# A change to a kernel

A Trainium2 kernel in raw Bass. Each change is traced through the code before it is run; then its result is given, and at the end why.

## The inputs

The reference program's inputs, by name, type and shape:

~~~text
dense_ctx: float32 [512, 16]
ids: int32 [512, 39]
tbl_0: float32 [12500, 16]
tbl_1: float32 [12500, 16]
tbl_2: float32 [1000, 16]
tbl_3: float32 [12500, 16]
tbl_4: float32 [1000, 16]
tbl_5: float32 [125000, 16]
tbl_6: float32 [12500, 16]
tbl_7: float32 [1250, 16]
tbl_8: float32 [1250, 16]
tbl_9: float32 [12500, 16]
tbl_10: float32 [1250, 16]
tbl_11: float32 [125000, 16]
tbl_12: float32 [12500, 16]
tbl_13: float32 [1000, 16]
tbl_14: float32 [1250, 16]
tbl_15: float32 [1250, 16]
tbl_16: float32 [1250, 16]
tbl_17: float32 [12500, 16]
tbl_18: float32 [12500, 16]
tbl_19: float32 [125000, 16]
tbl_20: float32 [125000, 16]
tbl_21: float32 [1000, 16]
tbl_22: float32 [12500, 16]
tbl_23: float32 [12500, 16]
tbl_24: float32 [1000, 16]
tbl_25: float32 [1000, 16]
tbl_26: float32 [1250, 16]
tbl_27: float32 [125000, 16]
tbl_28: float32 [1250, 16]
tbl_29: float32 [1000, 16]
tbl_30: float32 [1250, 16]
tbl_31: float32 [1250, 16]
tbl_32: float32 [1250, 16]
tbl_33: float32 [1250, 16]
tbl_34: float32 [1000, 16]
tbl_35: float32 [125000, 16]
tbl_36: float32 [1000, 16]
tbl_37: float32 [1000, 16]
tbl_38: float32 [125000, 16]
W_top1: float32 [208, 512]
b_top1: float32 [512]
W_top2: float32 [512, 256]
b_top2: float32 [256]
W_top3: float32 [256, 1]
L0_rec_W0: float32 [1521, 128]
L0_rec_W1: float32 [2496, 128]
~~~

## The kernel

This version passes the check below.

~~~python
from contextlib import ExitStack
import numpy as np
import concourse.bass as bass
from concourse import mybir
ALU = mybir.AluOpType
ACT = mybir.ActivationFunctionType
AX = mybir.AxisListType
F32 = mybir.dt.float32
F32R = mybir.dt.float32r
I32 = mybir.dt.int32
U32 = mybir.dt.uint32
P = 128
B = 512
F = 39
D = 16
HALF = 64
CB = 32
N = CB * D
CHUNKS = B // CB
SETS = 3
GP = SETS * F
SLOTS = -(-CB // SETS)
GW = SLOTS * D
SET_ROWS = [SLOTS, SLOTS, CB - 2 * SLOTS]
OFFSETS = F // 2 + 1
T0 = -(-OFFSETS // SETS)
T1 = -(-F // 2)
TILES = T0 + T1
LO = 64
XR = LO + F
DENSE = 16
M1, M2 = 512, 256
KINDS0 = "VWVW"
KINDS1 = "WPVPVPVPVPW"
GROUPS0 = [[t for t in (2 * g, 2 * g + 1) if t < T0] for g in range(len(KINDS0))]
GROUPS1 = [[T0 + 2 * g, T0 + 2 * g + 1] for g in range(len(KINDS1) - 2)] + [[TILES - 2], [TILES - 1]]
STEP = len(KINDS1) + len(KINDS0)
RING = 6
PAIRS = 3
SPREAD_AHEAD = 5
GATHER_AT = [s * STEP // SLOTS for s in range(SLOTS)]
TURN = 4
EVICT1_AT = 2
EVICT0_AT = 5
REDUCE1_AT = 2
REDUCE0_AT = 6
HI_AT = 4
LO_AT = 4
MULT_AHEAD = 3
class Spot:
    def __init__(self, layer, chunk, parity, k, index, bases, before):
        self.layer, self.chunk, self.parity, self.k = layer, chunk, parity, k
        self.kind = (KINDS0, KINDS1)[layer][k]
        self.tiles = (GROUPS0, GROUPS1)[layer][k]
        self.last = k == len((KINDS0, KINDS1)[layer]) - 1
        self.ring = index % RING
        self.pair = index % PAIRS
        self.rows = GP if layer == 0 else P
        self.first = isinstance(chunk, int) and chunk == 0
        self.late = isinstance(chunk, int) and chunk >= CHUNKS - 2
        self.final = isinstance(chunk, int) and chunk == CHUNKS - 1
        self.bases, self.upto = bases, before
    def count(self, kinds="WVP"):
        return sum(self.upto[x] for x in kinds) + sum(self.bases[x] for x in kinds)
def segment(groups, bases, start):
    seen, out = {"W": 0, "V": 0, "P": 0}, []
    for index, (layer, chunk, parity, k) in enumerate(groups, start):
        seen[(KINDS0, KINDS1)[layer][k]] += 1
        out.append(Spot(layer, chunk, parity, k, index, bases, dict(seen)))
    return out
def layer_groups(layer, chunk, parity):
    return [(layer, chunk, parity, k) for k in range(len((KINDS0, KINDS1)[layer]))]
def prologue():
    return segment(layer_groups(0, 0, 0) + layer_groups(0, 1, 1), {x: 0 for x in "WVP"}, 0)
def body(j):
    bases = {x: 2 * KINDS0.count(x) + j * (KINDS0 + KINDS1).count(x) for x in "WVP"}
    return segment(layer_groups(1, j, 0) + layer_groups(0, j + 2, 0)
                   + layer_groups(1, j + 1, 1) + layer_groups(0, j + 3, 1), bases, 2 * len(KINDS0))
def tail():
    bases = {x: 2 * KINDS0.count(x) + (CHUNKS - 2) * (KINDS0 + KINDS1).count(x) for x in "WVP"}
    return segment(layer_groups(1, CHUNKS - 2, 0) + layer_groups(1, CHUNKS - 1, 1), bases, 2 * len(KINDS0))
def head():
    return prologue() + body(0)[:TURN]
def turn(j):
    return body(j)[TURN:] + body(j + 2)[:TURN]
def rest():
    return tail()[TURN:]
def build(nc, ids, base, table, select, w0a, w0b, w1, wt1, bt1, wt2, bt2, wt3, dense, out):
    assert (2 * STEP) % RING == 0 and (2 * STEP) % PAIRS == 0
    with ExitStack() as ctx:
        def sb(name, shape, dt=F32):
            return ctx.enter_context(nc.sbuf_tensor(name, shape, dt))
        def sem(name):
            return ctx.enter_context(nc.semaphore(name))
        ids_sb = sb("ids_sb", [GP, CHUNKS * SLOTS], I32)
        base_sb = sb("base_sb", [GP, 1])
        rows_sb = sb("rows_sb", [GP, CHUNKS * SLOTS], U32)
        rows_now = sb("rows_now", [GP, 2, SLOTS], U32)
        found = sb("found", [GP, 2, GW])
        x_parts = sb("x_parts", [XR, CHUNKS * N], F32R)
        x_three = sb("x_three", [GP, 2, N])
        select_sb = sb("select_sb", [XR, TILES, P], F32R)
        w_sum = sb("w_sum", [P, TILES, P])
        w_hi = sb("w_hi", [P, TILES, P], F32R)
        w_lo = sb("w_lo", [P, TILES, P], F32R)
        z = sb("z", [P, RING, 2, N])
        staging = z[:, :, :, :].rearrange("p r a n -> p (r a n)")
        select_in = staging[0:XR, 0:TILES * P]
        w0b_sb = staging[0:GP, TILES * P:(TILES + T0) * P].rearrange("p (t m) -> p t m", m=P)
        z_hi = sb("z_hi", [P, RING, 2, N], F32R)
        z_lo = sb("z_lo", [P, RING, 2, N], F32R)
        h = sb("h", [P, 2, N])
        direct = sb("direct", [HALF, N])
        cur1 = sb("cur1", [P, N])
        feat_a = sb("feat_a", [P, B])
        feat_b = sb("feat_b", [HALF + DENSE, B])
        wt1a_sb = sb("wt1a_sb", [P, M1])
        wt1b_sb = sb("wt1b_sb", [HALF + DENSE, M1])
        wt2_sb = sb("wt2_sb", [P, M1 // P, M2])
        wt3_sb = sb("wt3_sb", [P, M2 // P])
        bt1_sb = sb("bt1_sb", [P, M1 // P])
        bt2_sb = sb("bt2_sb", [P, M2 // P])
        y_sb = sb("y_sb", [1, B])
        spread = ctx.enter_context(nc.psum_tensor("spread", [P, PAIRS, 2, N], F32))
        acc0 = ctx.enter_context(nc.psum_tensor("acc0", [P, N], F32))
        acc1 = ctx.enter_context(nc.psum_tensor("acc1", [P, N], F32))
        hid1 = [z[:, m // 2, m % 2, :] for m in range(M1 // P)]
        hid2 = [z[:, 2, m, :] for m in range(M2 // P)]
        hid1_acc = [spread[:, m // 2, m % 2, :] for m in range(M1 // P)]
        hid2_acc = [spread[:, 2, m, :] for m in range(M2 // P)]
        ids_in = sem("ids_in")
        select_in_done = sem("select_in_done")
        w0_in = sem("w0_in")
        w1_in = sem("w1_in")
        mlp_in = sem("mlp_in")
        rows_ready = sem("rows_ready")
        rows_placed = sem("rows_placed")
        select_ready = sem("select_ready")
        wsum_ready = sem("wsum_ready")
        whi_ready = sem("whi_ready")
        wlo_ready = sem("wlo_ready")
        gathered = [sem("gathered_even"), sem("gathered_odd")]
        gap_cleared = sem("gap_cleared")
        x_hi_done = sem("x_hi_done")
        x_lo_done = sem("x_lo_done")
        flat_in = [sem("flat_even"), sem("flat_odd")]
        three_in = [sem("three_even"), sem("three_odd")]
        spread_done = sem("spread_done")
        mult_done = sem("mult_done")
        hi_done = sem("hi_done")
        lo_done = {"V": sem("lo_done_vector"), "P": sem("lo_done_pool")}
        contracted = sem("contracted")
        h_ready = sem("h_ready")
        evicted = sem("evicted")
        reduced = sem("reduced")
        hid1_done = sem("hid1_done")
        hid1_relu = sem("hid1_relu")
        hid2_done = sem("hid2_done")
        hid2_relu = sem("hid2_relu")
        y_done = sem("y_done")
        y_ready = sem("y_ready")
        out_done = sem("out_done")
        n_flat, n_three = SETS, SETS - 1
        def dma_total(chunk, parity, per_chunk):
            return 8 * per_chunk * (chunk - parity) + 16 * per_chunk
        def columns(chunk):
            return bass.ds(chunk * N, N)
        block = ctx.enter_context(nc.Block())
        @block.sync
        def _(sp):
            sp.dma_start(ids_sb[:, :], ids).then_inc(ids_in, 16)
            sp.dma_start(base_sb[:, :], base).then_inc(ids_in, 16)
            sp.dma_start(select_in, select).then_inc(select_in_done, 16)
            sp.dma_start(w_sum[:, T0:, :], w1).then_inc(w1_in, 16)
            for dst, src in ((wt1a_sb[:, :], wt1[HALF:HALF + P, :]),
                             (wt1b_sb[0:HALF, :], wt1[0:HALF, :]),
                             (wt1b_sb[HALF:, :], wt1[HALF + P:, :]),
                             (wt2_sb[:, :, :], wt2), (wt3_sb[:, :], wt3), (bt1_sb[:, :], bt1),
                             (bt2_sb[:, :], bt2), (feat_b[HALF:, :], dense)):
                sp.dma_start(dst, src).then_inc(mlp_in, 16)
            def lay_out(chunk, par):
                sp.wait_ge(gathered[par], dma_total(chunk, par, SLOTS))
                for s in range(SETS):
                    w = SET_ROWS[s] * D
                    sp.dma_start(x_three[0:F, par, s * GW:s * GW + w],
                                 found[F * s:F * s + F, par, 0:w]).then_inc(flat_in[par], 16)
                sp.wait_ge(flat_in[par], dma_total(chunk, par, n_flat))
                for copy in range(1, SETS):
                    sp.dma_start(x_three[F * copy:F * copy + F, par, :],
                                 x_three[0:F, par, :]).then_inc(three_in[par], 16)
            lay_out(0, 0)
            lay_out(1, 1)
            with sp.Fori(0, CHUNKS - 3, 2) as j:
                for par in (0, 1):
                    if par == 0:
                        sp.wait_ge(mult_done, len(KINDS0) + j * STEP)
                    else:
                        sp.wait_ge(mult_done, 2 * len(KINDS0) + j * STEP)
                    lay_out(j + 2 + par, par)
            sp.wait_ge(y_ready, 1)
            sp.dma_start(out, y_sb[:, :]).then_inc(out_done, 16)
            sp.wait_ge(out_done, 16)
        @block.gpsimd
        def _(pool):
            def place_rows(chunk, par):
                nc.gpsimd.tensor_copy(rows_now[:, par, :],
                                      rows_sb[:, bass.ds(chunk * SLOTS, SLOTS)]).then_inc(rows_placed, 1)
                pool.wait_ge(rows_placed, chunk + 1)
                pool.nop(nofuse=True)
            def gather(par, slots):
                for s in slots:
                    pool.indirect_dma_start(
                        out=found[:, par, s * D:s * D + D], out_offset=None, in_=table,
                        in_offset=bass.IndirectOffsetOnAxis(ap=rows_now[:, par, s:s + 1], axis=0)
                    ).then_inc(gathered[par], 16)
            def low_part(spot):
                r, n = spot.rows, len(spot.tiles)
                pool.wait_ge(hi_done, spot.count("VP"))
                nc.gpsimd.tensor_tensor(z_lo[0:r, spot.ring, 0:n], z[0:r, spot.ring, 0:n],
                                        z_hi[0:r, spot.ring, 0:n], ALU.subtract).then_inc(lo_done["P"], 1)
            pool.wait_ge(rows_ready, 1)
            place_rows(0, 0)
            gather(0, range(SLOTS))
            place_rows(1, 1)
            gather(1, range(SLOTS))
            pool.wait_ge(flat_in[0], dma_total(0, 0, n_flat))
            place_rows(2, 0)
            gather(0, range(SLOTS))
            with pool.Fori(0, CHUNKS - 5, 2) as j:
                for n, spot in enumerate(body(j)):
                    at, nxt = n % STEP, j + n // STEP + 3
                    par = 1 - n // STEP
                    if spot.kind == "P":
                        low_part(spot)
                    if at == 0:
                        pool.wait_ge(flat_in[par], dma_total(nxt - 2, par, n_flat))
                        place_rows(nxt, par)
                    gather(par, [s for s in range(SLOTS) if GATHER_AT[s] == at])
            for n, spot in enumerate(body(CHUNKS - 4) + tail()):
                if spot.kind == "P":
                    low_part(spot)
                if n == 0:
                    pool.wait_ge(flat_in[1], dma_total(CHUNKS - 3, 1, n_flat))
                    place_rows(CHUNKS - 1, 1)
                    gather(1, range(SLOTS))
        @block.scalar
        def _(act):
            act.dma_start(w_sum[0:GP, 0:T0, :], w0a).then_inc(w0_in, 16)
            act.dma_start(w0b_sb[:, :, :], w0b).then_inc(w0_in, 16)
            act.wait_ge(select_in_done, 16)
            nc.scalar.activation(select_sb[:, :, :].rearrange("p t m -> p (t m)"), select_in,
                                 ACT.Copy).then_inc(select_ready, 1)
            act.wait_ge(wsum_ready, 1)
            nc.scalar.activation(w_hi[0:GP, 0:T0, :], w_sum[0:GP, 0:T0, :], ACT.Copy).then_inc(whi_ready, 1)
            act.wait_ge(w1_in, 16)
            nc.scalar.activation(w_hi[:, T0:, :], w_sum[:, T0:, :], ACT.Copy).then_inc(whi_ready, 1)
            def x_hi(chunk, par):
                act.wait_ge(flat_in[par], dma_total(chunk, par, n_flat))
                nc.scalar.activation(x_parts[0:F, columns(chunk)], x_three[0:F, par, :],
                                     ACT.Copy).then_inc(x_hi_done, 1)
            def high_part(spot):
                act.wait_ge(mult_done, spot.count())
                r, n = spot.rows, len(spot.tiles)
                nc.scalar.activation(z_hi[0:r, spot.ring, 0:n], z[0:r, spot.ring, 0:n],
                                     ACT.Copy).then_inc(hi_done, 1)
            def evict0(chunk, par, groups_done, reduced_before):
                act.wait_ge(contracted, groups_done)
                nc.scalar.activation(h[0:HALF, par, :], acc0[0:HALF, :], ACT.Relu).then_inc(h_ready, 1)
                nc.scalar.activation(h[HALF:P, par, :], acc0[0:HALF, :], ACT.Relu).then_inc(h_ready, 1)
                if reduced_before is not None:
                    act.wait_ge(reduced, reduced_before)
                nc.scalar.activation(direct[:, :], acc0[HALF:P, :], ACT.Relu).then_inc(evicted, 1)
            def evict1(j, groups_done):
                act.wait_ge(contracted, groups_done)
                act.wait_ge(reduced, 2 * j + 1)
                nc.scalar.activation(cur1[:, :], acc1[:, :], ACT.Relu).then_inc(evicted, 1)
            def run(spots):
                for n, spot in enumerate(spots):
                    if spot.kind in "VP":
                        high_part(spot)
                    if spot.layer == 0:
                        continue
                    before = spot.count() - 1 - spot.k
                    if spot.k == HI_AT and not spot.late:
                        x_hi(spot.chunk + 2, spot.parity)
                    if spot.k == EVICT1_AT and not spot.first:
                        evict1(spot.chunk - 1, before if spot.final else before - len(KINDS0))
                    if spot.k == EVICT0_AT and not spot.final:
                        evict0(spot.chunk + 1, 1 - spot.parity, before, 2 * spot.chunk + 1)
            act.wait_ge(gap_cleared, 1)
            x_hi(0, 0)
            lead = len(prologue())
            run(head()[:2])
            x_hi(1, 1)
            run(head()[2:lead])
            evict0(0, 0, len(KINDS0), None)
            run(head()[lead:])
            with act.Fori(0, CHUNKS - 3, 2) as j:
                run(turn(j))
            run(rest())
            evict1(CHUNKS - 1, tail()[-1].count())
            act.wait_ge(mlp_in, 16 * 8)
            for m in range(M1 // P):
                act.wait_ge(hid1_done, m + 1)
                nc.scalar.activation(hid1[m], hid1_acc[m], ACT.Relu, bias=bt1_sb[:, m:m + 1]).then_inc(hid1_relu, 1)
            for m in range(M2 // P):
                act.wait_ge(hid2_done, m + 1)
                nc.scalar.activation(hid2[m], hid2_acc[m], ACT.Relu, bias=bt2_sb[:, m:m + 1]).then_inc(hid2_relu, 1)
            act.wait_ge(y_done, 1)
            nc.scalar.activation(y_sb[:, :], acc0[0:1, :], ACT.Copy).then_inc(y_ready, 1)
        @block.vector
        def _(dve):
            def x_lo(chunk, par):
                dve.wait_ge(x_hi_done, chunk + 1)
                nc.vector.tensor_tensor(x_parts[LO:XR, columns(chunk)], x_three[0:F, par, :],
                                        x_parts[0:F, columns(chunk)], ALU.subtract).then_inc(x_lo_done, 1)
            def multiply(spot, reuses=True):
                r, n = spot.rows, len(spot.tiles)
                if spot.k == 0 and spot.layer == 0:
                    dve.wait_ge(three_in[spot.parity], dma_total(spot.chunk, spot.parity, n_three))
                if spot.k == 0 and spot.layer == 1:
                    dve.wait_ge(h_ready, 2 * spot.chunk + 2)
                if reuses:
                    dve.wait_ge(contracted, spot.count() - RING)
                dve.wait_ge(spread_done, spot.count())
                with_ = x_three[:, spot.parity, :] if spot.layer == 0 else h[:, spot.parity, :]
                nc.vector.tensor_tensor(z[0:r, spot.ring, 0:n], spread[0:r, spot.pair, 0:n],
                                        spread_rows(with_, n), ALU.mult).then_inc(mult_done, 1)
            def spread_rows(ap, n):
                return ap.unsqueeze(1).to_broadcast([ap.shape[0], n, N])
            def low_part(spot):
                r, n = spot.rows, len(spot.tiles)
                dve.wait_ge(hi_done, spot.count("VP"))
                nc.vector.tensor_tensor(z_lo[0:r, spot.ring, 0:n], z[0:r, spot.ring, 0:n],
                                        z_hi[0:r, spot.ring, 0:n], ALU.subtract).then_inc(lo_done["V"], 1)
            def reduce0(chunk, item):
                dve.wait_ge(evicted, item)
                nc.vector.tensor_reduce(feat_b[0:HALF, bass.ds(chunk * CB, CB)],
                                        direct[:, :].rearrange("p (b d) -> p b d", d=D), AX.X,
                                        ALU.add).then_inc(reduced, 1)
            def reduce1(chunk, item):
                dve.wait_ge(evicted, item)
                nc.vector.tensor_reduce(feat_a[:, bass.ds(chunk * CB, CB)],
                                        cur1[:, :].rearrange("p (b d) -> p b d", d=D), AX.X,
                                        ALU.add).then_inc(reduced, 1)
            dve.wait_ge(ids_in, 32)
            nc.vector.tensor_scalar(rows_sb[:, :], ids_sb[:, :], base_sb[:, 0:1], None,
                                    ALU.add).then_inc(rows_ready, 1)
            nc.vector.memset(x_parts[LO // 2:LO, :].bitcast(F32), 0.0).then_inc(gap_cleared, 1)
            dve.wait_ge(w0_in, 32)
            nc.vector.tensor_tensor(w_sum[0:GP, 0:T0, :], w_sum[0:GP, 0:T0, :], w0b_sb[:, :, :],
                                    ALU.add).then_inc(wsum_ready, 1)
            for n, (r, t) in enumerate(((GP, slice(0, T0)), (P, slice(T0, TILES)))):
                dve.wait_ge(whi_ready, n + 1)
                nc.vector.tensor_tensor(w_lo[0:r, t, :], w_sum[0:r, t, :], w_hi[0:r, t, :],
                                        ALU.subtract).then_inc(wlo_ready, 1)
            def run(spots, after, n_before=None):
                for n, spot in enumerate(spots):
                    if n_before is not None and n_before + n + MULT_AHEAD == len(KINDS0):
                        x_lo(1, 1)
                    if n + MULT_AHEAD < len(spots + after):
                        multiply((spots + after)[n + MULT_AHEAD],
                                 reuses=n_before is None or n_before + n + MULT_AHEAD >= RING)
                    if spot.kind == "V":
                        low_part(spot)
                    if n_before is not None and n_before + n == len(prologue()):
                        reduce0(0, 1)
                    if spot.layer == 0:
                        continue
                    if spot.k == REDUCE1_AT and not spot.first:
                        reduce1(spot.chunk - 1, 2 * spot.chunk + 1)
                    if spot.k == REDUCE0_AT and not spot.final:
                        reduce0(spot.chunk + 1, 2 * spot.chunk + 2)
                    if spot.k == LO_AT and not spot.late:
                        x_lo(spot.chunk + 2, spot.parity)
            x_lo(0, 0)
            for n, spot in enumerate(head()[:MULT_AHEAD]):
                multiply(spot, reuses=False)
            run(head(), turn(0)[:MULT_AHEAD], 0)
            with dve.Fori(0, CHUNKS - 3, 2) as j:
                run(turn(j), turn(j + 2)[:MULT_AHEAD])
            run(rest(), [])
            reduce1(CHUNKS - 1, 2 * CHUNKS)
        @block.tensor
        def _(pe):
            def spread_x(spot, reuses=True):
                if spot.k == 0 and spot.layer == 0:
                    pe.wait_ge(x_lo_done, spot.chunk + 1)
                if reuses:
                    pe.wait_ge(mult_done, spot.count() - PAIRS)
                for a, t in enumerate(spot.tiles):
                    last = nc.tensor.matmul(spread[0:spot.rows, spot.pair, a, :], select_sb[:, t, 0:spot.rows],
                                            x_parts[:, columns(spot.chunk)], start=True, stop=True)
                last.then_inc(spread_done, 1)
            def contract(spot, reuses=True):
                r = spot.rows
                acc = acc1[:, :] if spot.layer else acc0[:, :]
                if spot.k == 0 and spot.layer == 0 and not reuses and spot.parity:
                    pe.wait_ge(evicted, 1)
                elif spot.k == 0 and reuses:
                    pe.wait_ge(evicted, 2 * spot.chunk + 1 if spot.layer else 2 * spot.chunk - 2)
                if spot.kind == "W":
                    pe.wait_ge(mult_done, spot.count())
                    passes = [(w_sum, z, a) for a in range(len(spot.tiles))]
                else:
                    pe.wait_ge(hi_done, spot.count("VP"))
                    passes = [(w, z_hi, a) for a in range(len(spot.tiles)) for w in (w_hi, w_lo)]
                    passes += [(w_hi, z_lo, a) for a in range(len(spot.tiles))]
                for n, (w, of, a) in enumerate(passes):
                    if of is z_lo and a == 0:
                        pe.wait_ge(lo_done[spot.kind], spot.count(spot.kind))
                    last = nc.tensor.matmul(acc, w[0:r, spot.tiles[a], :], of[0:r, spot.ring, a, :],
                                            start=(spot.k == 0 and n == 0),
                                            stop=(spot.last and n == len(passes) - 1))
                last.then_inc(contracted, 1)
            pe.wait_ge(select_ready, 1)
            first, start = prologue(), body(0)
            for n, spot in enumerate(first[:SPREAD_AHEAD]):
                spread_x(spot, reuses=n >= PAIRS)
            pe.wait_ge(wlo_ready, 2)
            for n, spot in enumerate(first):
                spread_x((first + start)[n + SPREAD_AHEAD])
                contract(spot, reuses=False)
            with pe.Fori(0, CHUNKS - 3, 2) as j:
                spots, after = body(j), body(j + 2)
                for n, spot in enumerate(spots):
                    spread_x((spots + after)[n + SPREAD_AHEAD])
                    contract(spot)
            last = tail()
            for n, spot in enumerate(last):
                if n + SPREAD_AHEAD < len(last):
                    spread_x(last[n + SPREAD_AHEAD])
                contract(spot)
            pe.wait_ge(mlp_in, 16 * 8)
            pe.wait_ge(reduced, 2 * CHUNKS)
            for m in range(M1 // P):
                cols = slice(m * P, m * P + P)
                nc.tensor.matmul(hid1_acc[m], wt1b_sb[:, cols], feat_b[:, :], start=True, stop=False)
                nc.tensor.matmul(hid1_acc[m], wt1a_sb[:, cols], feat_a[:, :], start=False,
                                 stop=True).then_inc(hid1_done, 1)
            for m in range(M2 // P):
                for k in range(M1 // P):
                    if m == 0:
                        pe.wait_ge(hid1_relu, k + 1)
                    last = nc.tensor.matmul(hid2_acc[m], wt2_sb[:, k, m * P:m * P + P], hid1[k],
                                            start=(k == 0), stop=(k == M1 // P - 1))
                last.then_inc(hid2_done, 1)
            for k in range(M2 // P):
                pe.wait_ge(hid2_relu, k + 1)
                last = nc.tensor.matmul(acc0[0:1, :], wt3_sb[:, k:k + 1], hid2[k],
                                        start=(k == 0), stop=(k == M2 // P - 1))
            last.then_inc(y_done, 1)
def layout(inputs):
    ids = np.ascontiguousarray(inputs["ids"]).astype(np.int32)
    tables = [np.ascontiguousarray(inputs[f"tbl_{f}"]) for f in range(F)]
    by_set = np.zeros((SETS, F, CHUNKS, SLOTS), np.int32)
    for s in range(SETS):
        w = SET_ROWS[s]
        rows = ids.reshape(CHUNKS, CB, F)[:, s * SLOTS:s * SLOTS + w]
        by_set[s, :, :, 0:w] = rows.transpose(2, 0, 1)
    starts = np.cumsum([0] + [t.shape[0] for t in tables])[:F].astype(np.float32)
    w0 = np.asarray(inputs["L0_rec_W0"]).reshape(F, F, P)
    w0a, w0b = np.zeros((2, GP, T0, P), np.float32)
    select = np.zeros((XR, TILES, P), np.float32)
    i = np.arange(F)
    for o in range(OFFSETS):
        t, a = divmod(o, SETS)
        j = (i + o) % F
        w0a[F * a + i, t] = w0[i, j]
        if o:
            w0b[F * a + i, t] = w0[j, i]
        for part in (0, LO):
            select[part + j, t, F * a + i] = 1.0
    w1 = np.zeros((T1 * 2, HALF, P), np.float32)
    w1[0:F] = np.asarray(inputs["L0_rec_W1"]).reshape(F, HALF, P)
    for n in range(F):
        for part in (0, LO):
            select[part + n, T0 + n // 2, HALF * (n % 2):HALF * (n % 2) + HALF] = 1.0
    return {
        "ids": by_set.reshape(GP, CHUNKS * SLOTS),
        "base": np.tile(starts, SETS).reshape(GP, 1),
        "table": np.concatenate(tables),
        "select": select.reshape(XR, TILES * P),
        "w0a": w0a,
        "w0b": w0b,
        "w1": np.ascontiguousarray(w1.reshape(T1, P, P).transpose(1, 0, 2)),
        "wt1": np.asarray(inputs["W_top1"]),
        "bt1": np.ascontiguousarray(np.asarray(inputs["b_top1"]).reshape(M1 // P, P).T),
        "wt2": np.ascontiguousarray(np.asarray(inputs["W_top2"]).reshape(M1 // P, P, M2).transpose(1, 0, 2)),
        "bt2": np.ascontiguousarray(np.asarray(inputs["b_top2"]).reshape(M2 // P, P).T),
        "wt3": np.ascontiguousarray(np.asarray(inputs["W_top3"]).reshape(M2 // P, P).T),
        "dense": np.ascontiguousarray(np.asarray(inputs["dense_ctx"]).T),
    }
def kernel(**inputs):
    import concourse.bacc as bacc
    from concourse.bass_utils import run_bass_kernel_spmd
    nc = bacc.Bacc("TRN2", target_bir_lowering=False, num_devices=1)
    arrays, args = {}, []
    for name, a in layout(inputs).items():
        arrays[f"in_{name}_dram"] = a
        args.append(nc.dram_tensor(f"in_{name}_dram", a.shape, mybir.dt.from_np(a.dtype), kind="ExternalInput").ap())
    args.append(nc.dram_tensor("out_0_dram", (1, B), F32, kind="ExternalOutput").ap())
    build(nc, *args)
    got = run_bass_kernel_spmd(nc, [arrays], core_ids=[0]).results[0]["out_0_dram"]
    return got.reshape(B, 1)
~~~

## The check

Each version is built for the chip and then run in the instruction-level simulator with its race detector on. The run must end, and the outputs must be finite and agree with the reference within bounds. A version can fail by a data race, a semaphore race, a deadlock, NaN or inf, wrong values, a read of memory that it has not written, or a refusal by the build. The simulator fills memory that was never written with NaN and refuses most reads of bytes that still belong to an earlier tile.

## Change 1, to the kernel above

~~~diff
--- before.py
+++ after.py
@@ -30,23 +30,23 @@
 XR = LO + F
 DENSE = 16
 M1, M2 = 512, 256
-KINDS0 = "VWVW"
-KINDS1 = "WPVPVPVPVPW"
+KINDS0 = "WWVW"
+KINDS1 = "WVPWPVPVPVV"
 GROUPS0 = [[t for t in (2 * g, 2 * g + 1) if t < T0] for g in range(len(KINDS0))]
 GROUPS1 = [[T0 + 2 * g, T0 + 2 * g + 1] for g in range(len(KINDS1) - 2)] + [[TILES - 2], [TILES - 1]]
 STEP = len(KINDS1) + len(KINDS0)
 RING = 6
 PAIRS = 3
 SPREAD_AHEAD = 5
-GATHER_AT = [s * STEP // SLOTS for s in range(SLOTS)]
+GATHER_AT = [0, 1, 2, 3, 4, 6, 8, 10, 11, 12, 13]
 TURN = 4
 EVICT1_AT = 2
 EVICT0_AT = 5
 REDUCE1_AT = 2
-REDUCE0_AT = 6
-HI_AT = 4
-LO_AT = 4
-MULT_AHEAD = 3
+REDUCE0_AT = 5
+HI_AT = 8
+LO_AT = 10
+MULT_AHEAD = 2
 class Spot:
     def __init__(self, layer, chunk, parity, k, index, bases, before):
         self.layer, self.chunk, self.parity, self.k = layer, chunk, parity, k
@@ -60,6 +60,8 @@
         self.late = isinstance(chunk, int) and chunk >= CHUNKS - 2
         self.final = isinstance(chunk, int) and chunk == CHUNKS - 1
         self.bases, self.upto = bases, before
+    def spreads(self):
+        return self.chunk * len(KINDS1) + self.k + 1
     def count(self, kinds="WVP"):
         return sum(self.upto[x] for x in kinds) + sum(self.bases[x] for x in kinds)
 def segment(groups, bases, start):
@@ -97,15 +99,17 @@
         rows_sb = sb("rows_sb", [GP, CHUNKS * SLOTS], U32)
         rows_now = sb("rows_now", [GP, 2, SLOTS], U32)
         found = sb("found", [GP, 2, GW])
-        x_parts = sb("x_parts", [XR, CHUNKS * N], F32R)
+        x_rows = nc.dram_tensor("x_rows", (2, 2 * F, N), F32, kind="Internal")
         x_three = sb("x_three", [GP, 2, N])
-        select_sb = sb("select_sb", [XR, TILES, P], F32R)
+        x_turned = sb("x_turned", [GP, 2, T0, N])
+        x_parts = sb("x_parts", [XR, 2, N], F32R)
+        select_sb = sb("select_sb", [XR, T1, P], F32R)
         w_sum = sb("w_sum", [P, TILES, P])
         w_hi = sb("w_hi", [P, TILES, P], F32R)
         w_lo = sb("w_lo", [P, TILES, P], F32R)
         z = sb("z", [P, RING, 2, N])
         staging = z[:, :, :, :].rearrange("p r a n -> p (r a n)")
-        select_in = staging[0:XR, 0:TILES * P]
+        select_in = staging[0:XR, 0:T1 * P]
         w0b_sb = staging[0:GP, TILES * P:(TILES + T0) * P].rearrange("p (t m) -> p t m", m=P)
         z_hi = sb("z_hi", [P, RING, 2, N], F32R)
         z_lo = sb("z_lo", [P, RING, 2, N], F32R)
@@ -139,12 +143,14 @@
         wsum_ready = sem("wsum_ready")
         whi_ready = sem("whi_ready")
         wlo_ready = sem("wlo_ready")
+        wlast_ready = sem("wlast_ready")
         gathered = [sem("gathered_even"), sem("gathered_odd")]
         gap_cleared = sem("gap_cleared")
         x_hi_done = sem("x_hi_done")
         x_lo_done = sem("x_lo_done")
-        flat_in = [sem("flat_even"), sem("flat_odd")]
-        three_in = [sem("three_even"), sem("three_odd")]
+        rows_out = [sem("rows_out_even"), sem("rows_out_odd")]
+        x_in = [sem("x_even"), sem("x_odd")]
+        x_rest_in = [sem("x_rest_even"), sem("x_rest_odd")]
         spread_done = sem("spread_done")
         mult_done = sem("mult_done")
         hi_done = sem("hi_done")
@@ -160,16 +166,13 @@
         y_done = sem("y_done")
         y_ready = sem("y_ready")
         out_done = sem("out_done")
-        n_flat, n_three = SETS, SETS - 1
+        n_rows, n_x, n_rest = SETS, 2 * SETS, SETS
         def dma_total(chunk, parity, per_chunk):
             return 8 * per_chunk * (chunk - parity) + 16 * per_chunk
-        def columns(chunk):
-            return bass.ds(chunk * N, N)
         block = ctx.enter_context(nc.Block())
         @block.sync
         def _(sp):
             sp.dma_start(ids_sb[:, :], ids).then_inc(ids_in, 16)
-            sp.dma_start(base_sb[:, :], base).then_inc(ids_in, 16)
             sp.dma_start(select_in, select).then_inc(select_in_done, 16)
             sp.dma_start(w_sum[:, T0:, :], w1).then_inc(w1_in, 16)
             for dst, src in ((wt1a_sb[:, :], wt1[HALF:HALF + P, :]),
@@ -182,20 +185,26 @@
                 sp.wait_ge(gathered[par], dma_total(chunk, par, SLOTS))
                 for s in range(SETS):
                     w = SET_ROWS[s] * D
-                    sp.dma_start(x_three[0:F, par, s * GW:s * GW + w],
-                                 found[F * s:F * s + F, par, 0:w]).then_inc(flat_in[par], 16)
-                sp.wait_ge(flat_in[par], dma_total(chunk, par, n_flat))
-                for copy in range(1, SETS):
-                    sp.dma_start(x_three[F * copy:F * copy + F, par, :],
-                                 x_three[0:F, par, :]).then_inc(three_in[par], 16)
+                    sp.dma_start(x_rows[par, :, s * GW:s * GW + w].rearrange("(c f) n -> f c n", c=2),
+                                 found[F * s:F * s + F, par, 0:w].unsqueeze(1).to_broadcast([F, 2, w])
+                                 ).then_inc(rows_out[par], 16)
+                sp.wait_ge(rows_out[par], dma_total(chunk, par, n_rows))
+                def turned(tiles):
+                    for a in range(SETS):
+                        start = x_rows[par, SETS * tiles.start + a, 0:1]
+                        yield (x_turned[F * a:F * a + F, par, tiles.start:tiles.stop, :],
+                               bass.AP(start.tensor, start.offset, [[N, F], [SETS * N, len(tiles)], [1, N]]))
+                for a in range(SETS):
+                    sp.dma_start(x_three[F * a:F * a + F, par, :], x_rows[par, 0:F, :]).then_inc(x_in[par], 16)
+                for dst, src in turned(range(0, 2)):
+                    sp.dma_start(dst, src).then_inc(x_in[par], 16)
+                for dst, src in turned(range(2, T0)):
+                    sp.dma_start(dst, src).then_inc(x_rest_in[par], 16)
             lay_out(0, 0)
             lay_out(1, 1)
             with sp.Fori(0, CHUNKS - 3, 2) as j:
                 for par in (0, 1):
-                    if par == 0:
-                        sp.wait_ge(mult_done, len(KINDS0) + j * STEP)
-                    else:
-                        sp.wait_ge(mult_done, 2 * len(KINDS0) + j * STEP)
+                    sp.wait_ge(mult_done, (1 + par) * len(KINDS0) + j * STEP)
                     lay_out(j + 2 + par, par)
             sp.wait_ge(y_ready, 1)
             sp.dma_start(out, y_sb[:, :]).then_inc(out_done, 16)
@@ -223,7 +232,7 @@
             gather(0, range(SLOTS))
             place_rows(1, 1)
             gather(1, range(SLOTS))
-            pool.wait_ge(flat_in[0], dma_total(0, 0, n_flat))
+            pool.wait_ge(rows_out[0], dma_total(0, 0, n_rows))
             place_rows(2, 0)
             gather(0, range(SLOTS))
             with pool.Fori(0, CHUNKS - 5, 2) as j:
@@ -233,18 +242,19 @@
                     if spot.kind == "P":
                         low_part(spot)
                     if at == 0:
-                        pool.wait_ge(flat_in[par], dma_total(nxt - 2, par, n_flat))
+                        pool.wait_ge(rows_out[par], dma_total(nxt - 2, par, n_rows))
                         place_rows(nxt, par)
                     gather(par, [s for s in range(SLOTS) if GATHER_AT[s] == at])
             for n, spot in enumerate(body(CHUNKS - 4) + tail()):
                 if spot.kind == "P":
                     low_part(spot)
                 if n == 0:
-                    pool.wait_ge(flat_in[1], dma_total(CHUNKS - 3, 1, n_flat))
+                    pool.wait_ge(rows_out[1], dma_total(CHUNKS - 3, 1, n_rows))
                     place_rows(CHUNKS - 1, 1)
                     gather(1, range(SLOTS))
         @block.scalar
         def _(act):
+            act.dma_start(base_sb[:, :], base).then_inc(ids_in, 16)
             act.dma_start(w_sum[0:GP, 0:T0, :], w0a).then_inc(w0_in, 16)
             act.dma_start(w0b_sb[:, :, :], w0b).then_inc(w0_in, 16)
             act.wait_ge(select_in_done, 16)
@@ -255,8 +265,10 @@
             act.wait_ge(w1_in, 16)
             nc.scalar.activation(w_hi[:, T0:, :], w_sum[:, T0:, :], ACT.Copy).then_inc(whi_ready, 1)
             def x_hi(chunk, par):
-                act.wait_ge(flat_in[par], dma_total(chunk, par, n_flat))
-                nc.scalar.activation(x_parts[0:F, columns(chunk)], x_three[0:F, par, :],
+                act.wait_ge(x_in[par], dma_total(chunk, par, n_x))
+                if not isinstance(chunk, int) or chunk >= 2:
+                    act.wait_ge(spread_done, (chunk - 1) * len(KINDS1))
+                nc.scalar.activation(x_parts[0:F, par, :], x_three[0:F, par, :],
                                      ACT.Copy).then_inc(x_hi_done, 1)
             def high_part(spot):
                 act.wait_ge(mult_done, spot.count())
@@ -301,7 +313,7 @@
             evict1(CHUNKS - 1, tail()[-1].count())
             act.wait_ge(mlp_in, 16 * 8)
             for m in range(M1 // P):
-                act.wait_ge(hid1_done, m + 1)
+                act.wait_ge(hid1_done, M1 // P + m + 1)
                 nc.scalar.activation(hid1[m], hid1_acc[m], ACT.Relu, bias=bt1_sb[:, m:m + 1]).then_inc(hid1_relu, 1)
             for m in range(M2 // P):
                 act.wait_ge(hid2_done, m + 1)
@@ -312,20 +324,26 @@
         def _(dve):
             def x_lo(chunk, par):
                 dve.wait_ge(x_hi_done, chunk + 1)
-                nc.vector.tensor_tensor(x_parts[LO:XR, columns(chunk)], x_three[0:F, par, :],
-                                        x_parts[0:F, columns(chunk)], ALU.subtract).then_inc(x_lo_done, 1)
+                nc.vector.tensor_tensor(x_parts[LO:XR, par, :], x_three[0:F, par, :],
+                                        x_parts[0:F, par, :], ALU.subtract).then_inc(x_lo_done, 1)
             def multiply(spot, reuses=True):
                 r, n = spot.rows, len(spot.tiles)
                 if spot.k == 0 and spot.layer == 0:
-                    dve.wait_ge(three_in[spot.parity], dma_total(spot.chunk, spot.parity, n_three))
+                    dve.wait_ge(x_in[spot.parity], dma_total(spot.chunk, spot.parity, n_x))
+                if spot.k == 1 and spot.layer == 0:
+                    dve.wait_ge(x_rest_in[spot.parity], dma_total(spot.chunk, spot.parity, n_rest))
                 if spot.k == 0 and spot.layer == 1:
                     dve.wait_ge(h_ready, 2 * spot.chunk + 2)
                 if reuses:
                     dve.wait_ge(contracted, spot.count() - RING)
-                dve.wait_ge(spread_done, spot.count())
-                with_ = x_three[:, spot.parity, :] if spot.layer == 0 else h[:, spot.parity, :]
-                nc.vector.tensor_tensor(z[0:r, spot.ring, 0:n], spread[0:r, spot.pair, 0:n],
-                                        spread_rows(with_, n), ALU.mult).then_inc(mult_done, 1)
+                if spot.layer == 0:
+                    of = x_turned[:, spot.parity, spot.tiles[0]:spot.tiles[-1] + 1, :]
+                    by = x_three[:, spot.parity, :]
+                else:
+                    dve.wait_ge(spread_done, spot.spreads())
+                    of, by = spread[:, spot.pair, 0:n], h[:, spot.parity, :]
+                nc.vector.tensor_tensor(z[0:r, spot.ring, 0:n], of, spread_rows(by, n),
+                                        ALU.mult).then_inc(mult_done, 1)
             def spread_rows(ap, n):
                 return ap.unsqueeze(1).to_broadcast([ap.shape[0], n, N])
             def low_part(spot):
@@ -346,7 +364,7 @@
             dve.wait_ge(ids_in, 32)
             nc.vector.tensor_scalar(rows_sb[:, :], ids_sb[:, :], base_sb[:, 0:1], None,
                                     ALU.add).then_inc(rows_ready, 1)
-            nc.vector.memset(x_parts[LO // 2:LO, :].bitcast(F32), 0.0).then_inc(gap_cleared, 1)
+            nc.vector.memset(x_parts[LO // 2:LO, :, :].bitcast(F32), 0.0).then_inc(gap_cleared, 1)
             dve.wait_ge(w0_in, 32)
             nc.vector.tensor_tensor(w_sum[0:GP, 0:T0, :], w_sum[0:GP, 0:T0, :], w0b_sb[:, :, :],
                                     ALU.add).then_inc(wsum_ready, 1)
@@ -354,6 +372,7 @@
                 dve.wait_ge(whi_ready, n + 1)
                 nc.vector.tensor_tensor(w_lo[0:r, t, :], w_sum[0:r, t, :], w_hi[0:r, t, :],
                                         ALU.subtract).then_inc(wlo_ready, 1)
+            nc.vector.tensor_copy(w_hi[HALF:P, TILES - 1, :], w_lo[HALF:P, TILES - 1, :]).then_inc(wlast_ready, 1)
             def run(spots, after, n_before=None):
                 for n, spot in enumerate(spots):
                     if n_before is not None and n_before + n + MULT_AHEAD == len(KINDS0):
@@ -384,13 +403,15 @@
         @block.tensor
         def _(pe):
             def spread_x(spot, reuses=True):
-                if spot.k == 0 and spot.layer == 0:
+                if spot.layer == 0:
+                    return
+                if spot.k == 0:
                     pe.wait_ge(x_lo_done, spot.chunk + 1)
                 if reuses:
                     pe.wait_ge(mult_done, spot.count() - PAIRS)
                 for a, t in enumerate(spot.tiles):
-                    last = nc.tensor.matmul(spread[0:spot.rows, spot.pair, a, :], select_sb[:, t, 0:spot.rows],
-                                            x_parts[:, columns(spot.chunk)], start=True, stop=True)
+                    last = nc.tensor.matmul(spread[:, spot.pair, a, :], select_sb[:, t - T0, :],
+                                            x_parts[:, spot.parity, :], start=True, stop=True)
                 last.then_inc(spread_done, 1)
             def contract(spot, reuses=True):
                 r = spot.rows
@@ -402,6 +423,9 @@
                 if spot.kind == "W":
                     pe.wait_ge(mult_done, spot.count())
                     passes = [(w_sum, z, a) for a in range(len(spot.tiles))]
+                elif spot.tiles[0] == TILES - 1:
+                    pe.wait_ge(hi_done, spot.count("VP"))
+                    passes = [(w_hi, z_hi, 0), (w_hi, z_lo, 0)]
                 else:
                     pe.wait_ge(hi_done, spot.count("VP"))
                     passes = [(w, z_hi, a) for a in range(len(spot.tiles)) for w in (w_hi, w_lo)]
@@ -417,7 +441,7 @@
             first, start = prologue(), body(0)
             for n, spot in enumerate(first[:SPREAD_AHEAD]):
                 spread_x(spot, reuses=n >= PAIRS)
-            pe.wait_ge(wlo_ready, 2)
+            pe.wait_ge(wlast_ready, 1)
             for n, spot in enumerate(first):
                 spread_x((first + start)[n + SPREAD_AHEAD])
                 contract(spot, reuses=False)
@@ -432,12 +456,16 @@
                     spread_x(last[n + SPREAD_AHEAD])
                 contract(spot)
             pe.wait_ge(mlp_in, 16 * 8)
-            pe.wait_ge(reduced, 2 * CHUNKS)
-            for m in range(M1 // P):
-                cols = slice(m * P, m * P + P)
-                nc.tensor.matmul(hid1_acc[m], wt1b_sb[:, cols], feat_b[:, :], start=True, stop=False)
-                nc.tensor.matmul(hid1_acc[m], wt1a_sb[:, cols], feat_a[:, :], start=False,
-                                 stop=True).then_inc(hid1_done, 1)
+            early = B - CB
+            for batch, so_far in ((slice(0, early), 2 * CHUNKS - 1), (slice(early, B), 2 * CHUNKS)):
+                pe.wait_ge(reduced, so_far)
+                for m in range(M1 // P):
+                    cols = slice(m * P, m * P + P)
+                    nc.tensor.matmul(hid1_acc[m][:, batch], wt1b_sb[:, cols], feat_b[:, batch],
+                                     start=True, stop=False)
+                    last = nc.tensor.matmul(hid1_acc[m][:, batch], wt1a_sb[:, cols], feat_a[:, batch],
+                                            start=False, stop=True)
+                    last.then_inc(hid1_done, 1)
             for m in range(M2 // P):
                 for k in range(M1 // P):
                     if m == 0:
@@ -461,7 +489,7 @@
     starts = np.cumsum([0] + [t.shape[0] for t in tables])[:F].astype(np.float32)
     w0 = np.asarray(inputs["L0_rec_W0"]).reshape(F, F, P)
     w0a, w0b = np.zeros((2, GP, T0, P), np.float32)
-    select = np.zeros((XR, TILES, P), np.float32)
+    select = np.zeros((XR, T1, P), np.float32)
     i = np.arange(F)
     for o in range(OFFSETS):
         t, a = divmod(o, SETS)
@@ -469,18 +497,17 @@
         w0a[F * a + i, t] = w0[i, j]
         if o:
             w0b[F * a + i, t] = w0[j, i]
-        for part in (0, LO):
-            select[part + j, t, F * a + i] = 1.0
     w1 = np.zeros((T1 * 2, HALF, P), np.float32)
     w1[0:F] = np.asarray(inputs["L0_rec_W1"]).reshape(F, HALF, P)
-    for n in range(F):
+    w1[F] = w1[F - 1]
+    for n in range(T1 * 2):
         for part in (0, LO):
-            select[part + n, T0 + n // 2, HALF * (n % 2):HALF * (n % 2) + HALF] = 1.0
+            select[part + min(n, F - 1), n // 2, HALF * (n % 2):HALF * (n % 2) + HALF] = 1.0
     return {
         "ids": by_set.reshape(GP, CHUNKS * SLOTS),
         "base": np.tile(starts, SETS).reshape(GP, 1),
         "table": np.concatenate(tables),
-        "select": select.reshape(XR, TILES * P),
+        "select": select.reshape(XR, T1 * P),
         "w0a": w0a,
         "w0b": w0b,
         "w1": np.ascontiguousarray(w1.reshape(T1, P, P).transpose(1, 0, 2)),
~~~

### Trace

1. Hunks in order.
   - Constants: new kind strings, gather slots, REDUCE0_AT 5, HI_AT 8, LO_AT 10, MULT_AHEAD 2.
   - `spreads()` counts layer 1 spreads only.
   - Buffers: DRAM `x_rows`, SBUF `x_turned`; `x_parts` shrinks to two parities; `select_sb` to 20 tiles.
   - Semaphores: `wlast_ready`, `rows_out`, `x_in`, `x_rest_in` arrive; `flat_in` and `three_in` go.
   - sync: `lay_out` goes through DRAM. pool: waits on `rows_out`. scalar: `base` load, `x_hi` guard, `hid1_done` offset.
   - vector: layer 0 multiplies read `x_turned`; a `tensor_copy` into `w_hi`.
   - tensor: layer 0 spreads vanish, the last tile has two passes, hid1 is split by batch.
   - Host: tile 26 repeats field 38.

2. Sizes. T0=7, T1=20, TILES=27, STEP=15; 30 divides by 6 and 3. Per partition, `x_parts` falls from 32 to 4 KiB, `x_turned` adds 28 KiB, `select_sb` loses 3.5 KiB. Space shrinks. PSUM stays at 6+1+1 banks.

3. Does `turned` address the right rows? For a and tile t the row is 3t+a+i, with i up to 38. The largest is 18+2+38=58, below 78, and rows 39 to 77 repeat 0 to 38, so this is `j = (i + o) % F`. Offset 20 (t=6, a=2) meets zero weights and finite data. The columns written are 0:176, 176:352 and 352:512, so all 512 exist. `rows_out` waits for 3 DMAs before the reads.

4. DMA counts: `x_in` gets 3+3 per chunk, `x_rest_in` 3, `rows_out` 3. Chunk 2 asks for 32 times each count, which is two layouts. Multiply k=0 reads tiles 0-1 after `x_in`; k=1 adds `x_rest_in` for tiles 2 to 6.

5. Can `lay_out` overwrite data in use? For j=0 the waits are mult_done 4 and 8, the ends of chunks 0 and 1 in layer 0. For j=2 they are 34 and 38; chunk 2 ends at 23 and chunk 3 at 38. The `x_lo` of a chunk stands in DVE order before its k=2 multiply (at layer 1 k=10, after multiply k=1), and it waits for `x_hi_done`, so the ACT read is covered too. Those multiplies followed `x_in` and `x_rest_in`, hence `x_rows` reads have landed as well.

6. Pool reuse of `found` and `rows_now`: `place_rows(nxt)` waits for `rows_out` of nxt-2, which itself followed all 11 gathers of that parity. GATHER_AT has 11 entries, the greatest 13, all below 15.

7. `x_parts` with two parities: `x_hi(c+2)` waits for `spread_done` (c+1)*11, every spread of chunk c. At ACT k=8, spread k=10 is issued by PE before contract k=5, needing only multiply k=7. No cycle.

8. Staging: layer 0 multiplies no longer wait for a spread, so could they overwrite `select_in` (elements 0 to 2559, rings 0 to 2) while ACT reads it? DVE first passes `dve.wait_ge(whi_ready, n + 1)`, from ACT activations after the select one, and the Trainium skill (PSUM page) calls the ScalarE queue strict FIFO. `w0b_sb`, elements 3456 to 4351, is consumed by the DVE add, whose `wsum_ready` precedes `whi_ready`. Covered.

9. Prologue by hand: multiplies 0 to 5 need no contract. PE at n=3 issues spread 8, wanting mult_done 6 and x_lo_done 1; both come without it. DVE low 2 needs ACT high 2, then contract 2 and 3 run, `evict0(0)` sees contracted 4, h_ready reaches 2, and multiply 8 goes. Contract 4 waits for evicted 1. A middle step n: PE waits for multiply n+2, which DVE issues before low n and which needs contracted n-3. Flow continues. At k=5, evict0 and reduce0 meet after high 5 with reduced 2c+1 from k=2.

10. Tile 26 arithmetic: both halves of z are x38*h. With `w_hi` holding hi above and lo below, two passes give (hi+lo)*(z_hi+z_lo). KINDS1[10] is V, so the special branch is taken and not the W path. Values fit, provided the lower half really receives lo.

11. Who orders that copy? The lines are `nc.vector.tensor_tensor(w_lo[0:r, t, :], ...).then_inc(wlo_ready, 1)` with t = 7..26, and immediately `nc.vector.tensor_copy(w_hi[HALF:P, TILES - 1, :], w_lo[HALF:P, TILES - 1, :])`. The copy reads partitions 64 to 127 of tile 26: the last 128 columns that the preceding instruction writes. The waits in between: none. `whi_ready` 2 was passed before the producer. `wlo_ready` is incremented twice and now waited on by nobody, since PE moved to `wlast_ready`.

12. Does same-engine order close it? The Trainium skill, on VectorE, says that the DRAIN does not make a same-engine read after write safe, and measures a copy of the tail of the previous output coming back stale without a semaphore. That is this shape. Against it, the same page's held model: the copy's input starts in quadrant 2 while the previous read started in quadrant 0, so it may be held until earlier Vector work ends. That is an undocumented timing model, not a semaphore; no printed line orders the pair. The copy also overwrites `w_hi` bytes that the subtraction reads, equally without a wait.

13. Other reads of Vector results by Vector in the code pass through a round trip: `low_part` reads z after `hi_done`, the `w_lo` subtraction reads w_sum after `whi_ready`. The new copy alone lacks one.

14. Tail: reduced 31 leaves only reduce1(15), so columns 0:480 of both features are ready. The second `start=True` clears bits, not data, in a bank whose first group is closed. ACT waits for hid1_done 4+m+1, and different m are different banks. The z rings that become hid1 are free after all contracts.

15. Weighing: addressing, counts, reuse and progress hold. The one unordered pair of instructions is the second `w_lo` subtraction and the `tensor_copy`, on every schedule, at start-up before any matmul that uses the copied tile. A race detector that judges by semaphores should report it as a data race. The doubt is whether the detector takes Vector program order, or the held start, as enough.

Verdict before the run: it fails with a data race (chance of passing: 27 in 100).

### Result

The version failed with a data race.

~~~text
RaceCondition: Single-core race (core 0)
READ(w_lo) without proper synchronization with prior op WRITE(w_lo) which is DVE instruction #5, but this READ is only synchronized with DVE instructions through #3.
Prior Instruction I-734 : DVE TensorTensor wait:S[whi_ready]>=2 out=[dt.float32r@w_lo_set+896:[[3456, 128], [1, 2560]]] in=[dt.float32@w_sum_set+896:[[3456, 128], [1, 2560]], dt.float32r@w_hi_set+896:[[3456, 128], [1, 2560]]] op=AluOpType.subtract  update:S[wlo_ready]++1
Current Instruction I-735 : DVE TensorCopy out=[dt.float32r@w_hi_set+224512:[[3456, 64], [1, 128]]] in=[dt.float32r@w_lo_set+224512:[[3456, 64], [1, 128]]]  update:S[wlast_ready]++1
~~~

## Trying a fix

Step 11 found it: I-734 is the second `w_lo` subtraction, DVE instruction #5, updating `wlo_ready`; I-735 is the `tensor_copy` into `w_hi`, synchronized only through #3. The copy needs a wait for `wlo_ready` to reach 2, which also orders its overwrite after the subtraction's `w_hi` read.

~~~diff
--- before.py
+++ after.py
@@ -373,4 +373,5 @@
                 nc.vector.tensor_tensor(w_lo[0:r, t, :], w_sum[0:r, t, :], w_hi[0:r, t, :],
                                         ALU.subtract).then_inc(wlo_ready, 1)
+            dve.wait_ge(wlo_ready, 2)
             nc.vector.tensor_copy(w_hi[HALF:P, TILES - 1, :], w_lo[HALF:P, TILES - 1, :]).then_inc(wlast_ready, 1)
             def run(spots, after, n_before=None):
~~~

Both subtractions increment `wlo_ready`, so the count 2 arrives only after instruction #5 has finished reading `w_hi` and writing `w_lo`. Neither subtraction needs anything after the new wait, so it cannot deadlock, and PE inherits the order through `wlast_ready`. No storage is added. The remaining risk is a later fault that the start-up race hid, in the DRAM layout, the two-parity `x_parts` or the split hid1; the counts traced there hold. Chance of passing: 86 in 100.

The patched version passed the check.

The run confirms that the added wait removes the reported race and that no further fault shows in the simulator; the patched version was not run on a chip. The patch cures the fault and keeps all of the change. It gives up the freedom of the start-up copy, and of the Vector work behind it, to begin before both `w_lo` subtractions complete. The pass covers the change's hunks together and proves none of them alone.

## Why change 1 failed

A Vector instruction that reads what an earlier Vector instruction wrote needs a wait that proves the writer complete, or an explicit drain; program order is not enough. That program order is not enough comes from the message and from the Trainium skill's VectorE page. Before the change no Vector instruction read `w_lo`, and TensorE waited for both subtractions. Harm on a chip is unclear: that page's held model, which it says no vendor document describes, would hold this copy.

The trace in hindsight. Steps 11 and 12 decided it, and they hold: they name the exact pair, the absent wait, and the `wlo_ready` increments left without a waiter. Step 15's doubt, whether the checker takes Vector program order or the held start as enough, is settled: it takes neither here. The second hazard in step 12, the overwrite of `w_hi`, is not in the patched version, because the added wait orders it too. The pass of the patched version agrees with the trace on addressing, DMA counts, reuse and progress, in the simulator only.

To carry over. When a change adds a Vector instruction that reads what an earlier Vector instruction wrote, find a wait that proves the writer complete, directly or through another engine, or an explicit drain between the two. When a consumer's wait moves to a new semaphore, check whether the old one still needs a waiter.
